# A change to a kernel

A Trainium2 kernel in raw Bass. Each change is traced through the code before it is run; then its result is given, and at the end why.

## The inputs

The reference program's inputs, by name, type and shape:

~~~text
x: float32 [3125, 128]
src: int32 [50000]
dst: int32 [50000]
edge_attr_64: float32 [50000, 64]
edge_type_6: int32 [50000]
L0_gnn_W1l: float32 [128, 128]
L0_gnn_b1: float32 [128]
L0_gnn_W1r: float32 [128, 128]
L0_gnn_W2l: float32 [128, 128]
L0_gnn_b2: float32 [128]
L0_gnn_W2r: float32 [128, 128]
L1_gnn_nw1: float32 [128, 128]
L1_gnn_nb1: float32 [128]
L1_gnn_nw2: float32 [128, 128]
L1_gnn_nb2: float32 [128]
L1_gnn_ew1: float32 [64, 128]
L1_gnn_eb1: float32 [128]
L1_gnn_ew2: float32 [128, 128]
L1_gnn_eb2: float32 [128]
L1_gnn_m0w1: float32 [384, 128]
L1_gnn_m0b1: float32 [128]
L1_gnn_m0w2: float32 [128, 128]
L1_gnn_m0b2: float32 [128]
L1_gnn_m1w1: float32 [384, 128]
L1_gnn_m1b1: float32 [128]
L1_gnn_m1w2: float32 [128, 128]
L1_gnn_m1b2: float32 [128]
L1_gnn_aw1: float32 [128, 128]
L1_gnn_ab1: float32 [128]
L1_gnn_aw2: float32 [128, 128]
L1_gnn_ab2: float32 [128]
L2_gnn_W_l: float32 [6, 128, 128]
L2_gnn_W_r: float32 [6, 128, 128]
L2_gnn_b: float32 [6, 128]
L2_gnn_emb: float32 [6, 128]
L2_gnn_gamma: float32 [128]
L2_gnn_beta: float32 [128]
L3_gnn_W: float32 [128, 128]
L3_gnn_b: float32 [128]
~~~

## The kernel

This version passes the check below. Parts that the changes do not touch are left out, as marked.

~~~python
from contextlib import ExitStack
import concourse.bass as bass
from concourse import mybir
from concourse.alu_op_type import AluOpType as ALU
F32 = mybir.dt.float32
I32 = mybir.dt.int32
ACT = mybir.ActivationFunctionType
AX_X = mybir.AxisListType.X
DVE_ENGINE = (mybir.EngineType.DVE,)
PE_ENGINE = (mybir.EngineType.PE,)
P = 128
N_NODES = 3125
N_EDGES = 50000
D = 128
D_EDGE = 64
TYPES = 6
# ... lines 17 to 23 stand in the diff
BODY = 16
HALF = BODY // 2
PAIRS = BODY // 2
ITERS = NCH // BODY
# ... lines 28 to 45 stand in the diff
        ("m0b2", D), ("m1b2", D), ("gamma", D), ("beta", D)]
def columns(parts):
    at, out = 0, {}
# ... lines 49 to 54 left out
SPREAD = ["m0b2", "m1b2", "gamma", "beta"]
def gnn_kernel(nc, src, dst, etype, x, ea, wpack, rows, out):
    ctx = ExitStack()
    with ctx:
        def sb(name, shape, dt=F32):
            return ctx.enter_context(nc.sbuf_tensor(name, shape, dt))
        def sem(name):
            return ctx.enter_context(nc.semaphore(name))
        rec_dram = nc.dram_tensor("records", (NS + EPAD - N_EDGES, REC), F32).ap()
        hb_dram = nc.dram_tensor("backward_messages", (2 * NS, HB), F32).ap()
        h1_dram = nc.dram_tensor("table_h1", (NPAD, D), F32).ap()
        uw_dram = [nc.dram_tensor(f"table_uw{m}", (NPAD, 2 * D), F32).ap() for m in range(2)]
# ... lines 67 to 73 stand in the diff
        spread = sb("bias_spread", [P, len(SPREAD), D])
        def W(name, lo=0, n=None):
            a, b = W_AT[name]
            return w_sb[:, a + lo:(a + lo + n if n else b)]
        def R(name):
            a, b = R_AT[name]
            return r_sb[0:1, a:b]
        iota128 = sb("iota128", [P, P])
        ident = sb("ident", [P, P])
        tri = sb("tri", [P, P])
        ones = sb("ones_sq", [P, P])
        iota_b = sb("iota_blocks", [P, NB])
# ... lines 86 to 92 stand in the diff
        l2_row = sb("l2_bias_row", [1, D])
        start = sb("first_chunks", [P, 2, NB])
        blkrow = sb("block_of_chunk", [1, 2, NCH], I32)
        dloc = sb("dst_local", [P, NCHX])
        sloc = sb("src_local", [P, NCHX])
        cw = sb("edge_weight", [P, NCHX])
        srcidx = sb("src_rows", [P, NCHX], I32)
        yidx = sb("y_rows", [P, NCHX], I32)
        posidx = sb("back_slots", [P, NCHX], I32)
        types1h = sb("types_onehot", [P, NCHX, TYPES])
# ... lines 103 to 108 stand in the diff
        small = sb("small", [P, 8, NB])
        ints = sb("small_ints", [P, 2, NB], I32)
        arena = sb("arena", [P, ARENA])
        top = [0]
        def take(n):
            top[0] += n
            assert top[0] <= ARENA
            return arena[:, top[0] - n:top[0]]
# ... lines 117 to 119 left out
        fld = take(4 * EC).rearrange("p (k e) -> p k e", k=4)
        tmp_f = take(3 * EC).rearrange("p (k e) -> p k e", k=3)
        rec_row = take(EC).bitcast(I32)
# ... lines 123 to 134 stand in the diff
        nA, nB, nC, nD = nodes
        gathered = take(PAIRS * 2 * 2 * D)
        gat_sb = gathered.rearrange("p (n k f) -> p n k f", n=PAIRS, k=2)
        nE = gathered[:, 0:NB * D].rearrange("p (b f) -> p b f", b=NB)
        table = take(NB * 2 * D)
# ... lines 140 to 158 stand in the diff
        consts = sem("consts")
# ... lines 160 to 178 stand in the diff
        y_out = [sem(f"y_out{h}") for h in range(8)]
# ... lines 180 to 191 left out
        S = {name: Stage(groups, taker) for name, groups, taker in [
            ("xT", GROUPS, "act"), ("aggT", GROUPS, "act"), ("h1", GROUPS, "act"), ("h1T", GROUPS, "act"),
            ("agg2T", GROUPS, "act"), ("o0", GROUPS, "dve"), ("x1T", GROUPS, "act"), ("nh", GROUPS, "act"),
            ("emb", GROUPS, "act"),
            ("uw0", TABLE_GROUPS, "act"), ("accT0", GROUPS, "act"), ("new0", GROUPS, "dve"),
            ("ah0", GROUPS, "act"), ("emb0", GROUPS, "act"),
# ... lines 198 to 212 left out
        class Linear:
            def __init__(self, name, number, rows_dram, index, counts=False, weighted=False, stored=0):
# ... lines 215 to 221 left out
                self.mm = sem(name + "_mm")
                self.added = sem(name + "_added")
        class Message:
            def __init__(self, m, stored):
# ... lines 226 to 229 left out
                self.loaded = [sem(f"m{m}_loaded{h}") for h in range(2)]
# ... lines 231 to 239 stand in the diff
                self.added = sem(f"m{m}_added")
# ... lines 241 to 246 stand in the diff
        pass_b = Linear("b", 1, h1_dram, srcidx, stored=16)
# ... lines 248 to 255 left out
        def _(sp):
# ... lines 257 to 259 left out
            sp.dma_start(w_sb[:, :], wpack).then_inc(w_in, 16)
            sp.dma_start(r_sb[:, :], rows).then_inc(w_in, 16)
            for k, name in enumerate(SPREAD):
# ... lines 263 to 295 stand in the diff
            for L in layers:
                sp.wait_ge(S[f"uw{L.m}"].out, S[f"uw{L.m}"].end)
# ... lines 298 to 312 stand in the diff
                    sp.dma_start(hb_in[:, q, :, :].rearrange("p c r -> p (c r)"),
                                 hb_by_lane[:, bass.ds(col, 4 * HB)]).then_inc(L.b_in[q], 16)
                for q in range(4):
                    load_quad(q, q * 4 * HB)
                with sp.Fori(0, LASTI) as i:
                    for q in range(4):
                        sp.wait_ge(L.b_mm, i * PAIRS + 2 * q + 2)
# ... lines 320 to 333 left out
        def _(pool):
# ... lines 335 to 347 left out
            pool.iota(pad_row, [[1, EC]], base=0, channel_multiplier=EC,
                      allow_small_or_imprecise_dtypes=True).then_inc(consts, 1)
# ... lines 350 to 373 stand in the diff
                        out=gat_sb[:, n, k, 0:wide], out_offset=None, in_=rows,
                        in_offset=bass.IndirectOffsetOnAxis(ap=gring[:, 2 * n + k:2 * n + k + 1], axis=0))\
# ... lines 376 to 431 left out
        def _(act):
            def evacuate(name, dst_t, func=ACT.Copy, bias=None):
                st = S[name]
                for g in range(GROUPS):
                    act.wait_ge(st.mm, st.mm0 + g + 1)
                    src_ps = banks[g % 4][:, 0:width(g)]
                    if bias is None:
# ... lines 439 to 444 stand in the diff
                act.wait_ge(norm_var, k + 1)
# ... lines 446 to 451 stand in the diff
            evacuate("h1T", nB)
# ... lines 453 to 457 left out
            for L in layers:
                m = L.m
                st = S[f"uw{m}"]
                for g in range(st.groups):
                    n = min(2, NB - 2 * g)
# ... lines 463 to 478 stand in the diff
                    act.wait_ge(L.sent[n], i * 32 + L.sent0)
# ... lines 480 to 492 stand in the diff
                    evacuate("emb0", nD, ACT.Identity, W("ab2"))
# ... lines 494 to 496 left out
            for b in range(NB):
                if b >= 8:
                    act.wait_ge(y_out[b % 8], 16 * (b // 8))
                for h, (lo, hi) in enumerate(((0, 4 * D), (4 * D, TYPES * D))):
                    act.wait_ge(st.mm, st.mm0 + 2 * b + h + 1)
# ... lines 502 to 510 left out
        def _(dve):
            links = [0]
            def link(ins):
                links[0] += 1
                ins.then_inc(chain, 1)
                dve.wait_ge(chain, links[0])
# ... lines 517 to 526 left out
            for key in range(2):
# ... lines 528 to 560 left out
                link(dve.scalar_tensor_tensor(out=tmp_f[:, 0, :], in0=tmp_f[:, 1, :], scalar=float(NCH),
                                              in1=tmp_f[:, 2, :], op0=ALU.mult, op1=ALU.add))
                if key == 0:
# ... lines 564 to 612 stand in the diff
            link(dve.tensor_copy(sloc[:, every], mc_i[:, 1, :]))
# ... lines 614 to 637 left out
            def linear(p):
                def hot(i, n):
                    for k in range(2):
                        col = i * BODY + (2 * n + k)
                        last = dve.tensor_scalar(onehot[:, n % 4, k, :], iota128[:, :], dloc[:, bass.ds(col, 1)],
                                                 cw[:, bass.ds(col, 1)] if p.weighted else None, ALU.is_equal,
                                                 *([ALU.mult] if p.weighted else []))
                    last.then_inc(p.onehot, 1)
# ... lines 646 to 664 left out
                dve.wait_ge(p.added, NCH)
            def message(L):
                def hot(i, n):
                    for k in range(2):
# ... lines 669 to 682 stand in the diff
                        dve.wait_ge(L.c6, i * BODY + 2 * n)
                        dve.tensor_tensor(c6, sum_ps[n % 2][:, 256:256 + 2 * TYPES].rearrange("p (k t) -> p k t", k=2),
                                          types1h[:, bass.ds(i * BODY + 2 * n, 2), :], ALU.mult).then_inc(L.c6, 1)
# ... lines 686 to 688 left out
                    if L.m == 0:
                        dve.wait_ge(L.c6, i * BODY + (2 * n + 1))
                        dve.tensor_reduce(cw[:, bass.ds(i * BODY + 2 * n, 2)], c6, AX_X, ALU.add).then_inc(L.c6, 1)
# ... lines 692 to 694 left out
                for h in range(2):
# ... lines 696 to 713 stand in the diff
                        dve.wait_ge(L.sent[k], i * 32 + (L.sent0 + 32))
                    list_half(pring, posidx, 0, i * BODY + BODY, L.pos_ready)
# ... lines 716 to 737 stand in the diff
                    add(i, PAIRS - 1, blks)
                dve.wait_ge(L.b_added, NCH)
            def norm(k, to):
# ... lines 741 to 745 left out
                dve.tensor_reduce(small[:, 1, :], nE, AX_X, ALU.add).then_inc(norm_var, 1)
# ... lines 747 to 794 left out
            dve.tensor_tensor(nC, acc[:, :, 0:D], nA, ALU.add).then_inc(ready["hT"], 1)
            dve.wait_ge(S["o3"].out, S["o3"].end)
            link(dve.tensor_tensor(nD, nD, nA, ALU.add))
            norm(4, nC).then_inc(out_done, 1)
# ... lines 799 to 814 stand in the diff
                if before >= 0:
                    last_stage = list(S.values())[before]
                    pe.wait_ge(last_stage.out, last_stage.end)
                for g in range(st.groups):
                    if g >= 4:
                        pe.wait_ge(st.out, st.out0 + g - 3)
                    emit(g, banks[g % 4]).then_inc(st.mm, 1)
# ... lines 822 to 843 left out
            def linear(p):
                with pe.Fori(0, ITERS) as i:
                    for n in range(PAIRS):
                        pe.wait_ge(p.onehot, i * PAIRS + (n + 1))
                        pe.wait_ge(p.added, i * BODY + 2 * max(n - 1, 0))
                        pe.wait_ge(p.gathered[n], i * 32 + (p.gathered0 + 32))
                        for k in range(2):
# ... lines 851 to 854 left out
                            last = pe.matmul(sum_ps[n % 2][:, k * 256:k * 256 + D], onehot[:, n % 4, k, :],
# ... lines 856 to 887 stand in the diff
                    pe.wait_ge(L.added, i * BODY + 2 * max(n - 1, 0))
                    for k in range(2):
                        if L.m == 0:
# ... lines 891 to 915 stand in the diff
                                             hb_in[:, n // 2, 2 * (n % 2) + k, :], start=True, stop=True)
                        last.then_inc(L.b_mm, 1)
# ... lines 918 to 984 left out
def kernel(**inputs):
# ... lines 986 to 989 left out
    def edge_list(v, fill):
        flat = np.full(EPAD, fill, v.dtype)
        flat[:N_EDGES] = v
# ... lines 993 to 999 stand in the diff
    for name in ("nw1", "nw2", "aw1", "aw2", "m0w2", "m1w2"):
# ... lines 1001 to 1006 left out
    for name, (lo, hi) in W_AT.items():
# ... lines 1008 to 1013 left out
    for name, (lo, hi) in R_AT.items():
# ... lines 1015 to 1017 left out
    ea = np.zeros((EPAD, D_EDGE), np.float32)
# ... lines 1019 to 1029 left out
~~~

## The check

Each version is built for the chip and then run in the instruction-level simulator with its race detector on. The run must end, and the outputs must be finite and agree with the reference within bounds. A version can fail by a data race, a semaphore race, a deadlock, NaN or inf, wrong values, a read of memory that it has not written, or a refusal by the build. The simulator fills memory that was never written with NaN and refuses most reads of bytes that still belong to an earlier tile.

## Change 1, to the kernel above

~~~diff
--- before.py
+++ after.py
@@ -17,7 +17,10 @@
 EPS = 1e-5
 NB = -(-N_NODES // P)
 NPAD = NB * P
-EC = -(-N_EDGES // P)
+SORT_GROUPS = 7
+SORT_BODY = 4 * SORT_GROUPS
+EC = -(-N_EDGES // P // SORT_BODY) * SORT_BODY
+SORT_ITERS = EC // SORT_BODY
 EPAD = EC * P
 NCH = -(-(N_EDGES + NB * (P - 1)) // P // 16) * 16
 NS = NCH * P
@@ -28,18 +31,16 @@
 LASTI = ITERS - 1
 NCHX = NCH + BODY
 FIELDS = 4
-REC = D_EDGE + FIELDS
+EW = 2 * D
+REC = EW + FIELDS
 HB = D + 2
 ACCW = D + TYPES
-PIECES = 8
-PIECE = -(-EC // PIECES)
-MCH = NCH // PIECES
 ARENA = 36800
 GROUPS = -(-NB // 4)
-assert NCH % BODY == 0 and NCH % PIECES == 0 and NCH // 4 <= P
+assert NCH % BODY == 0 and NCH // 4 <= P
 assert NCH * P >= N_EDGES + NB * (P - 1) - (P - 1)
 WEIGHTS = [("w1l", D), ("w1r", D), ("w2l", D), ("w2r", D), ("nw1", D), ("nw2", D), ("aw1", D), ("aw2", D),
-           ("ew1", D), ("ew2t", D), ("w3", D), ("m0w1", 3 * D), ("m0w2", D), ("m1w1", 3 * D), ("m1w2", D),
+           ("ewa", D), ("ewb", D), ("ew2t", D), ("w3", D), ("m0w1", 3 * D), ("m0w2", D), ("m1w1", 3 * D), ("m1w2", D),
            ("wl", TYPES * D), ("wr", TYPES * D), ("nb1", 1), ("nb2", 1), ("ab1", 1), ("ab2", 1), ("eb1", 1),
            ("eb2", 1)]
 ROWS = [("b1", D), ("b2", D), ("ab2", D), ("b3", D), ("m0b1", D), ("m1b1", D), ("lb", 2 * TYPES * D),
@@ -67,7 +68,7 @@
         y_dram = nc.dram_tensor("table_y", (NPAD * TYPES, D), F32).ap()
         x3_dram = nc.dram_tensor("table_x3", (NPAD, D), F32).ap()
         blk_dram = nc.dram_tensor("chunk_blocks", (2, NCH), I32).ap()
-        rec_by_lane = rec_dram[0:NS, :].rearrange("(p c) r -> p (c r)", p=P)
+        rec_by_lane = rec_dram[0:NS, :].rearrange("(p c) r -> p c r", p=P)
         hb_by_lane = hb_dram[0:NS, :].rearrange("(p c) r -> p (c r)", p=P)
         w_sb = sb("weights", [P, W_COLS])
         r_sb = sb("bias_rows", [1, R_COLS])
@@ -86,7 +87,7 @@
         iota_t = sb("iota_types", [P, TYPES])
         chunk_no = sb("chunk_no", [P, 4])
         eps_col = sb("eps_col", [P, 1])
-        we2 = sb("edge_to_hidden", [P, 2, 2, D])
+        we2 = sb("edge_to_hidden", [P, EW])
         wca = sb("node_to_table", [P, 2, 2, D])
         c_row = sb("hidden_bias_rows", [1, 2, D])
         wrs = sb("wr_sum", [P, D])
@@ -103,6 +104,7 @@
         invdeg = sb("inv_degree", [P, NB])
         indeg = sb("in_degree", [P, NB])
         icnt = sb("inv_type_count", [P, NB, TYPES])
+        srow = sb("sort_index_ring", [P, SORT_BODY], I32)
         gring = sb("gather_index_ring", [P, BODY], I32)
         pring = sb("scatter_index_ring", [P, BODY], I32)
         lane_row = sb("blank_slot_rows", [P, NCH])
@@ -123,12 +125,13 @@
         pad_row = take(EC)
         onehot_b = take(NB * (EC + 1)).rearrange("p (b e) -> p b e", b=NB)
         running = take(NB * (EC + 1)).rearrange("p (b e) -> p b e", b=NB)
-        staging = take(2 * PIECE * REC).rearrange("p (h e r) -> p h e r", h=2, r=REC)
-        rec_blank = arena[:, top[0]:top[0] + 26 * REC].rearrange("p (c r) -> p c r", r=REC)
-        take(26 * REC)
-        hb_blank = take(13 * HB).rearrange("p (c r) -> p c r", r=HB)
-        meta = onehot_b.rearrange("p b e -> p (b e)")[:, 0:2 * MCH * REC]\
-            .rearrange("p (h c r) -> p h c r", h=2, r=REC)
+        staging = take(SORT_BODY * REC).rearrange("p (e r) -> p e r", r=REC)
+        ea_sb = take(SORT_BODY * D_EDGE).rearrange("p (g f) -> p g f", g=SORT_GROUPS)
+        ea_t = take(2 * 2 * P).rearrange("p (n f) -> p n f", n=2)
+        hid_sb = take(2 * 4 * P).rearrange("p (n f) -> p n f", n=2)
+        rec_blank = take(REC)
+        hb_blank = take(HB)
+        meta = onehot_b.rearrange("p b e -> p (b e)")[:, 0:NCH * FIELDS].rearrange("p (c r) -> p c r", r=FIELDS)
         top[0] = 0
         acc = take(NB * ACCW).rearrange("p (b f) -> p b f", b=NB)
         nodes = [take(NB * D).rearrange("p (b f) -> p b f", b=NB) for _ in range(4)]
@@ -140,19 +143,17 @@
         lt = table.rearrange("p (b f) -> p b f", b=NB)
         y_ring = table[:, 0:8 * TYPES * D].rearrange("p (n f) -> p n f", n=8)
         onehot = take(4 * 2 * P).rearrange("p (n k f) -> p n k f", n=4, k=2)
-        ot_sb = take(2 * 2 * P).rearrange("p (n f) -> p n f", n=2)
-        eat_sb = take(2 * 2 * P).rearrange("p (n f) -> p n f", n=2)
-        hid_sb = take(2 * 2 * P).rearrange("p (n f) -> p n f", n=2)
+        ot_sb = take(4 * 2 * P).rearrange("p (n f) -> p n f", n=4)
         pre = take(2 * 2 * (2 * D + 2)).rearrange("p (n k f) -> p n k f", n=2, k=2)
         hf_sb = take(2 * 2 * D).rearrange("p (n k f) -> p n k f", n=2, k=2)
         hb_sb = take(PAIRS * 2 * HB).rearrange("p (n k f) -> p n k f", n=PAIRS, k=2)
-        rec_sb = take(2 * HALF * REC).rearrange("p (h c r) -> p h c r", h=2, r=REC)
+        e_sb = take(2 * HALF * D).rearrange("p (h c f) -> p h c f", h=2, f=D)
         hb_in = take(4 * 4 * HB).rearrange("p (q c r) -> p q c r", q=4, r=HB)
         c6 = take(2 * TYPES).rearrange("p (k t) -> p k t", k=2)
         def flat(node):
             return node.rearrange("p b f -> p (b f)")
         banks = [ctx.enter_context(nc.psum_tensor(f"bank{i}", [P, 512], F32)) for i in range(8)]
-        tr_ps, hid_ps, pre_ps, sum_ps = banks[0:2], banks[2:4], banks[4:6], banks[6:8]
+        tr_ps, pre_ps, sum_ps = banks[0:2], banks[2:6], banks[6:8]
         keys_in = sem("keys_in")
         x_in = sem("x_in")
         w_in = sem("w_in")
@@ -160,19 +161,26 @@
         const_links = sem("const_links")
         blanks = sem("blanks")
         blanks_out = sem("blanks_out")
+        hb_blanks_out = sem("hb_blanks_out")
         rank_tot = sem("rank_tot")
         rank_sum = sem("rank_sum")
         map_ready = sem("map_ready")
         map_out = sem("map_out")
         map_in = sem("map_in")
-        fields_in = [sem(f"fields_in{h}") for h in range(2)]
-        ea_in = [sem(f"ea_in{h}") for h in range(2)]
-        rec_out = [sem(f"rec_out{h}") for h in range(2)]
-        meta_in = [sem(f"meta_in{h}") for h in range(2)]
-        meta_used = sem("meta_used")
+        ranked = sem("ranked")
+        ea_in = [sem(f"ea_in{g}") for g in range(SORT_GROUPS)]
+        ea_turned = sem("ea_turned")
+        ea_turned_out = sem("ea_turned_out")
+        e_hid = sem("e_hid")
+        e_hid_out = sem("e_hid_out")
+        e_mm = sem("e_mm")
+        rec_ready = sem("rec_ready")
+        rec_out = [sem(f"rec_out{g}") for g in range(SORT_GROUPS)]
+        meta_in = sem("meta_in")
         lane_rows = sem("lane_rows")
         sort_done = sem("sort_done")
         fold_mm = sem("fold_mm")
+        folded = sem("folded")
         chain = sem("vector_chain")
         tables = sem("tables_stored")
         waits_passed = sem("waits_passed")
@@ -231,9 +239,8 @@
                 self.onehot = sem(f"m{m}_onehot")
                 self.turned = sem(f"m{m}_turned")
                 self.turned_out = sem(f"m{m}_turned_out")
-                self.hid = sem(f"m{m}_hid")
-                self.hid_out = sem(f"m{m}_hid_out")
                 self.pre = sem(f"m{m}_pre")
+                self.half = sem(f"m{m}_half_summed")
                 self.summed = sem(f"m{m}_summed")
                 self.relu = sem(f"m{m}_relu")
                 self.mm = sem(f"m{m}_mm")
@@ -241,6 +248,7 @@
                 self.c6 = sem(f"m{m}_c6")
                 self.b_in = [sem(f"b{m}_in{q}") for q in range(4)]
                 self.b_onehot = sem(f"b{m}_onehot")
+                self.b_onehot_dve = sem(f"b{m}_onehot_by_vector")
                 self.b_mm = sem(f"b{m}_mm")
                 self.b_added = sem(f"b{m}_added")
         pass_a = Linear("a", 0, x, srcidx, counts=True)
@@ -263,33 +271,32 @@
                 a, b = R_AT[name]
                 sp.dma_start(spread[:, k, :], rows[0:1, a:b].to_broadcast([P, D])).then_inc(w_in, 16)
             sp.wait_ge(blanks, 3)
-            for k in range(NCH // 26):
-                sp.dma_start(rec_by_lane[:, k * 26 * REC:(k + 1) * 26 * REC],
-                             rec_blank.rearrange("p c r -> p (c r)")).then_inc(blanks_out, 16)
-            for s in range(PIECES):
-                h, lo, hi = s % 2, s * PIECE, min((s + 1) * PIECE, EC)
-                if s >= 2:
-                    sp.wait_ge(rec_out[h], 16 * PIECE * (s // 2))
-                sp.dma_start(staging[:, h, 0:hi - lo, 0:D_EDGE],
-                             ea.rearrange("(p e) f -> p e f", p=P)[:, lo:hi, :]).then_inc(ea_in[h], 16)
-            for k in range(NCH // 13):
-                sp.dma_start(hb_by_lane[:, k * 13 * HB:(k + 1) * 13 * HB],
-                             hb_blank.rearrange("p c r -> p (c r)")).then_inc(blanks_out, 16)
+            sp.dma_start(rec_by_lane, rec_blank.unsqueeze(1).to_broadcast([P, NCH, REC])).then_inc(blanks_out, 16)
+            def load_features(g, col):
+                sp.dma_start(ea_sb[:, g, :],
+                             ea.rearrange("(p e) f -> p (e f)", p=P)[:, bass.ds(col, 4 * D_EDGE)])\
+                    .then_inc(ea_in[g], 16)
+            for g in range(SORT_GROUPS):
+                load_features(g, g * 4 * D_EDGE)
+            sp.dma_start(hb_by_lane.rearrange("p (c r) -> p c r", r=HB),
+                         hb_blank.unsqueeze(1).to_broadcast([P, NCH, HB])).then_inc(hb_blanks_out, 16)
+            with sp.Fori(0, SORT_ITERS - 1) as i:
+                for g in range(SORT_GROUPS):
+                    sp.wait_ge(ea_turned, i * SORT_GROUPS + (g + 1))
+                    load_features(g, (i + 1) * (SORT_BODY * D_EDGE) + g * 4 * D_EDGE)
             sp.wait_ge(map_ready, 2)
             for k in range(2):
                 sp.dma_start(blk_dram[k].rearrange("(q c) -> q c", c=4),
                              ints[0:NCH // 4, k, 0:4]).then_inc(map_out, 16)
             sp.wait_ge(map_out, 32)
             sp.dma_start(blkrow[0:1, :, :], blk_dram.rearrange("(a k) c -> a k c", a=1)).then_inc(map_in, 16)
-            sp.wait_ge(rec_out[0], 16 * PIECE * (PIECES // 2))
-            sp.wait_ge(rec_out[1], 16 * (EC - PIECE * (PIECES // 2)))
-            for s in range(PIECES):
-                if s >= 2:
-                    sp.wait_ge(meta_used, s - 1)
-                sp.dma_start(meta[:, s % 2, :, :].rearrange("p c r -> p (c r)"),
-                             rec_by_lane[:, s * MCH * REC:(s + 1) * MCH * REC]).then_inc(meta_in[s % 2], 16)
+            for g in range(SORT_GROUPS):
+                sp.wait_ge(rec_out[g], 64 * SORT_ITERS)
+            for k in range(4):
+                part = slice(k * NCH // 4, (k + 1) * NCH // 4)
+                sp.dma_start(meta[:, part, :], rec_by_lane[:, part, EW:REC]).then_inc(meta_in, 16)
             sp.wait_ge(sort_done, 1)
-            sp.wait_ge(blanks_out, 16 * (NCH // 26 + NCH // 13))
+            sp.wait_ge(hb_blanks_out, 16)
             sp.dma_start(nA, x.rearrange("(b p) f -> p b f", p=P)).then_inc(x_in, 16)
             sp.wait_ge(S["h1"].out, S["h1"].end)
             sp.dma_start(h1_dram.rearrange("(b p) f -> p b f", p=P), nD).then_inc(tables, 16)
@@ -298,15 +305,15 @@
                 table_v = uw_dram[L.m].rearrange("(b p) f -> p b f", p=P)
                 sp.dma_start(table_v[:, :, 0:D], lt[:, :, D:2 * D]).then_inc(tables, 16)
                 sp.dma_start(table_v[:, :, D:2 * D], lt[:, :, 0:D]).then_inc(tables, 16)
-                def load_half(h, col):
-                    sp.dma_start(rec_sb[:, h, :, :].rearrange("p c r -> p (c r)"),
-                                 rec_by_lane[:, bass.ds(col, HALF * REC)]).then_inc(L.loaded[h], 16)
+                def load_half(h, chunk):
+                    sp.dma_start(e_sb[:, h, :, :], rec_by_lane[:, bass.ds(chunk, HALF), L.m * D:(L.m + 1) * D])\
+                        .then_inc(L.loaded[h], 16)
                 for h in range(2):
-                    load_half(h, h * HALF * REC)
+                    load_half(h, h * HALF)
                 with sp.Fori(0, LASTI) as i:
                     for h in range(2):
-                        sp.wait_ge(L.turned, i * PAIRS + 4 * h + 4)
-                        load_half(h, (i + 1) * (BODY * REC) + h * HALF * REC)
+                        sp.wait_ge(L.half, i * PAIRS + (4 * h + 4))
+                        load_half(h, (i + 1) * BODY + h * HALF)
                 for n in range(PAIRS):
                     sp.wait_ge(L.sent[n], L.sent0 + PER_PASS)
                 def load_quad(q, col):
@@ -350,24 +357,24 @@
             pool.iota(lane_row[:, :], [[1, NCH]], base=NS, channel_multiplier=NCH,
                       allow_small_or_imprecise_dtypes=True).then_inc(lane_rows, 1)
             pool.wait_ge(const_links, 4)
-            pool.memset(rec_blank[:, :, D_EDGE + 1:D_EDGE + 2], -1.0).then_inc(blanks, 1)
-            pool.memset(hb_blank[:, :, D:D + 1], -1.0).then_inc(blanks, 1)
+            pool.memset(rec_blank[:, EW + 1:EW + 2], -1.0).then_inc(blanks, 1)
+            pool.memset(hb_blank[:, D:D + 1], -1.0).then_inc(blanks, 1)
             pool.affine_select(out=ident[:, :], in_=ident[:, :], compare_op=ALU.not_equal, fill=1.0,
                                base=0, pattern=[[-1, P]], channel_multiplier=1).then_inc(consts, 1)
             pool.affine_select(out=tri[:, :], in_=ones[:, :], compare_op=ALU.is_ge, fill=0.0,
                                base=-1, pattern=[[1, P]], channel_multiplier=-1).then_inc(consts, 1)
             pool.memset(small[:, 7, :], 1.0).then_inc(blanks, 1)
-            pool.wait_ge(blanks_out, 16 * (NCH // 26))
-            for s in range(PIECES):
-                h, lo, hi = s % 2, s * PIECE, min((s + 1) * PIECE, EC)
-                pool.wait_ge(fields_in[h], s // 2 + 1)
-                pool.wait_ge(ea_in[h], 16 * (s // 2 + 1))
-                for e in range(lo, hi):
-                    pool.indirect_dma_start(
-                        out=rec_dram, out_offset=bass.IndirectOffsetOnAxis(ap=rec_row[:, e:e + 1], axis=0),
-                        in_=staging[:, h, e - lo, :], in_offset=None).then_inc(rec_out[h], 16)
             def passed():
                 pool.sem_inc(waits_passed, 1)
+            pool.wait_ge(blanks_out, 16)
+            with pool.Fori(0, SORT_ITERS) as i:
+                for g in range(SORT_GROUPS):
+                    pool.wait_ge(rec_ready, i * SORT_GROUPS + (g + 1))
+                    passed()
+                    for e in range(4 * g, 4 * g + 4):
+                        pool.indirect_dma_start(
+                            out=rec_dram, out_offset=bass.IndirectOffsetOnAxis(ap=srow[:, e:e + 1], axis=0),
+                            in_=staging[:, e, :], in_offset=None).then_inc(rec_out[g], 16)
             def gather(p, rows, n, wide):
                 for k in range(2):
                     pool.indirect_dma_start(
@@ -439,6 +446,19 @@
                         act.activation(span(dst_t, g), src_ps, func).then_inc(st.out, 1)
                     else:
                         act.activation(span(dst_t, g), src_ps, func, bias=bias).then_inc(st.out, 1)
+            def onehots_by_source(L):
+                with act.Fori(0, ITERS) as i:
+                    for n in range(PAIRS):
+                        if n % 2 == 0:
+                            act.wait_ge(L.b_in[n // 2], i * 16 + 16)
+                        if n % 4 == 3:
+                            continue
+                        act.wait_ge(L.b_mm, i * PAIRS + max(n - 3, 0))
+                        for k in range(2):
+                            act.activation(ot_sb[:, n % 4, k * P:(k + 1) * P], iota128[:, :], ACT.Square, scale=-1.0,
+                                           bias=hb_in[:, n // 2, 2 * (n % 2) + k, D:D + 1])
+                        act.activation(onehot[:, n % 4, :, :].rearrange("p k f -> p (k f)"), ot_sb[:, n % 4, :],
+                                       ACT.Relu, scale=-1.0, bias=ones[:, 0:1]).then_inc(L.b_onehot, 1)
             def norm(k):
                 act.wait_ge(norm_centred, k + 1)
                 act.activation(flat(nE), flat(nD), ACT.Square).then_inc(norm_squared, 1)
@@ -446,6 +466,26 @@
                 act.activation(small[:, 2, :], small[:, 1, :], ACT.Sqrt, bias=eps_col[:, 0:1],
                                scale=1.0 / D).then_inc(norm_std, 1)
             act.wait_ge(consts, 8)
+            act.wait_ge(w_in, 16 * (2 + len(SPREAD)))
+            act.wait_ge(fold_mm, 1)
+            for m in range(2):
+                act.activation(wca[:, m, 0, :], W(f"m{m}w1", 2 * D, D), ACT.Copy)
+                act.activation(wca[:, m, 1, :], W(f"m{m}w1", 0, D), ACT.Copy)
+                act.activation(c_row[0:1, m, :], banks[1][0:1, 256 + m * D:256 + (m + 1) * D], ACT.Copy)
+            act.activation(we2[:, :], banks[1][:, 0:EW], ACT.Copy).then_inc(folded, 1)
+            def features_out(i, g):
+                act.wait_ge(ea_turned, i * SORT_GROUPS + (g + 1))
+                act.wait_ge(e_hid, i * SORT_GROUPS + max(g - 1, 0))
+                act.activation(ea_t[:, g % 2, :], banks[g % 2][:, 0:2 * P], ACT.Copy).then_inc(ea_turned_out, 1)
+            def hidden_out(i, g):
+                act.wait_ge(e_hid, i * SORT_GROUPS + (g + 1))
+                act.wait_ge(e_mm, i * SORT_GROUPS + max(g - 1, 0))
+                act.activation(hid_sb[:, g % 2, :], banks[2 + g % 2][:, :], ACT.Relu, bias=W("eb1"))\
+                    .then_inc(e_hid_out, 1)
+            with act.Fori(0, SORT_ITERS) as i:
+                for g in range(SORT_GROUPS):
+                    features_out(i, g)
+                    hidden_out(i, g)
             evacuate("xT", nB)
             evacuate("aggT", nC)
             evacuate("h1", nD, ACT.Relu)
@@ -463,16 +503,10 @@
                     act.wait_ge(st.mm, st.mm0 + g + 1)
                     act.activation(lt[:, 2 * g:2 * g + n, :].rearrange("p b f -> p (b f)"),
                                    banks[g % 4][:, 0:n * 2 * D], ACT.Copy).then_inc(st.out, 1)
-                def turned_out(i, n):
-                    act.wait_ge(L.turned, i * PAIRS + (n + 1))
-                    act.wait_ge(L.pre, i * PAIRS + max(n - 1, 0))
-                    act.activation(ot_sb[:, n % 2, :], tr_ps[n % 2][:, 0:2 * P], ACT.Copy)
-                    act.activation(eat_sb[0:D_EDGE, n % 2, :], tr_ps[n % 2][0:D_EDGE, 2 * P:4 * P], ACT.Copy)\
+                def turned_out(n, count):
+                    act.wait_ge(L.turned, count + 1)
+                    act.activation(ot_sb[:, n % 4, :], tr_ps[n % 2][:, 0:2 * P], ACT.Copy)\
                         .then_inc(L.turned_out, 1)
-                def hidden_out(i, n):
-                    act.wait_ge(L.hid, i * PAIRS + (n + 1))
-                    act.activation(hid_sb[:, n % 2, :], hid_ps[n % 2][:, 0:2 * P], ACT.Relu, bias=W("eb1"))\
-                        .then_inc(L.hid_out, 1)
                 def relu(i, n):
                     act.wait_ge(L.summed, i * PAIRS + (n + 1))
                     act.wait_ge(L.mm, i * PAIRS + max(n - 1, 0))
@@ -480,13 +514,15 @@
                     act.activation(hf_sb[:, n % 2, :, :], pre[:, n % 2, :, 0:D], ACT.Relu)
                     act.activation(hb_sb[:, n, :, :], pre[:, n % 2, :, D:2 * D + 2], ACT.Relu)\
                         .then_inc(L.relu, 1)
+                turned_out(0, 0)
                 with act.Fori(0, ITERS) as i:
                     for n in range(PAIRS):
-                        turned_out(i, n)
-                        hidden_out(i, n)
+                        act.wait_ge(L.mm, i * PAIRS + max(n - 2, 0))
+                        turned_out(n + 1, i * PAIRS + (n + 1))
                         if n:
                             relu(i, n - 1)
                     relu(i, PAIRS - 1)
+                onehots_by_source(L)
                 evacuate(f"accT{m}", nB)
                 evacuate(f"ah{m}", nB, ACT.Relu, W("ab1"))
                 if m == 0:
@@ -564,49 +600,42 @@
                     link(dve.tensor_copy(fld[:, 3, :], tmp_f[:, 0, :]))
                 else:
                     link(dve.tensor_tensor(tmp_f[:, 0, :], tmp_f[:, 0, :], pad_row, ALU.add))
-                    link(dve.tensor_copy(rec_row, tmp_f[:, 0, :]))
-            for s in range(PIECES):
-                h, lo, hi = s % 2, s * PIECE, min((s + 1) * PIECE, EC)
-                if s >= 2:
-                    dve.wait_ge(rec_out[h], 16 * PIECE * (s // 2))
-                dve.tensor_copy(staging[:, h, 0:hi - lo, D_EDGE:REC].rearrange("p e r -> p r e"),
-                                fld[:, :, lo:hi]).then_inc(fields_in[h], 1)
-                if s == 1:
-                    shape = [P, 4, NB - 1]
-                    cmp = running.rearrange("p b e -> p (b e)")[:, 0:4 * (NB - 1)].rearrange("p (c b) -> p c b", c=4)
-                    for key in range(2):
-                        link(dve.tensor_tensor(cmp, start[:, key, 1:NB].unsqueeze(1).to_broadcast(shape),
-                                               chunk_no[:, :].unsqueeze(2).to_broadcast(shape), ALU.is_le))
-                        link(dve.tensor_reduce(small[:, 0, 0:4], cmp, AX_X, ALU.add))
-                        dve.tensor_copy(ints[:, key, 0:4], small[:, 0, 0:4]).then_inc(map_ready, 1)
-                    dve.wait_ge(w_in, 16 * (2 + len(SPREAD)))
-                    for m in range(2):
-                        dve.tensor_copy(wca[:, m, 0, :], W(f"m{m}w1", 2 * D, D))
-                        dve.tensor_copy(wca[:, m, 1, :], W(f"m{m}w1", 0, D))
-                        dve.wait_ge(fold_mm, m + 1)
-                        dve.tensor_copy(we2[:, m, :, :],
-                                        banks[2 + m][:, 0:D].unsqueeze(1).to_broadcast([P, 2, D]))
-                        dve.tensor_tensor(c_row[0:1, m, :], banks[2 + m][0:1, 256:256 + D], R(f"m{m}b1"), ALU.add)
-                    dve.tensor_reduce(wrs[:, :], W("wr").rearrange("p (t f) -> p f t", t=TYPES), AX_X, ALU.add)
-                    link(dve.tensor_reduce(l2_row[0:1, :], R("lb").rearrange("p (t f) -> p f t", t=2 * TYPES),
-                                           AX_X, ALU.add))
-                    link(dve.memset(cw[:, :], 0.0))
-                    link(dve.memset(yidx[:, :], 0))
-                    link(dve.memset(srcidx[:, :], 0))
-                    link(dve.memset(posidx[:, :], 0))
-                    link(dve.memset(dloc[:, :], -1.0))
-                    link(dve.memset(sloc[:, :], 0.0))
+                    dve.tensor_copy(rec_row, tmp_f[:, 0, :]).then_inc(ranked, 1)
+                    dve.wait_ge(ranked, 1)
+            with dve.Fori(0, SORT_ITERS) as i:
+                for g in range(SORT_GROUPS):
+                    dve.wait_ge(rec_out[g], i * 64)
+                    dve.tensor_copy(srow[:, 4 * g:4 * g + 4], rec_row[:, bass.ds(i * SORT_BODY + 4 * g, 4)])
+                    dve.tensor_copy(staging[:, 4 * g:4 * g + 4, EW:REC].rearrange("p e r -> p r e"),
+                                    fld[:, :, bass.ds(i * SORT_BODY + 4 * g, 4)])
+                    dve.wait_ge(e_mm, i * SORT_GROUPS + (g + 1))
+                    for k in range(2):
+                        last = dve.tensor_copy(staging[:, 4 * g + k:4 * g + 4:2, 0:EW],
+                                               banks[4 + 2 * (g % 2) + k][:, :].rearrange("p (e f) -> p e f", e=2))
+                    last.then_inc(rec_ready, 1)
+            shape = [P, 4, NB - 1]
+            cmp = running.rearrange("p b e -> p (b e)")[:, 0:4 * (NB - 1)].rearrange("p (c b) -> p c b", c=4)
+            for key in range(2):
+                link(dve.tensor_tensor(cmp, start[:, key, 1:NB].unsqueeze(1).to_broadcast(shape),
+                                       chunk_no[:, :].unsqueeze(2).to_broadcast(shape), ALU.is_le))
+                link(dve.tensor_reduce(small[:, 0, 0:4], cmp, AX_X, ALU.add))
+                dve.tensor_copy(ints[:, key, 0:4], small[:, 0, 0:4]).then_inc(map_ready, 1)
+            dve.tensor_reduce(wrs[:, :], W("wr").rearrange("p (t f) -> p f t", t=TYPES), AX_X, ALU.add)
+            dve.tensor_reduce(l2_row[0:1, :], R("lb").rearrange("p (t f) -> p f t", t=2 * TYPES), AX_X, ALU.add)
+            dve.memset(cw[:, :], 0.0)
+            dve.memset(yidx[:, :], 0)
+            dve.memset(srcidx[:, :], 0)
+            dve.memset(posidx[:, :], 0)
+            dve.memset(dloc[:, :], -1.0)
+            link(dve.memset(sloc[:, :], 0.0))
             mc_i = running.rearrange("p b e -> p (b e)")[:, 0:2 * NCH].bitcast(I32).rearrange("p (k c) -> p k c", k=2)
             mc_f = running.rearrange("p b e -> p (b e)")[:, 2 * NCH:5 * NCH].rearrange("p (k c) -> p k c", k=3)
-            for s in range(PIECES):
-                part = slice(s * MCH, (s + 1) * MCH)
-                dve.wait_ge(meta_in[s % 2], 16 * (s // 2 + 1))
-                fields = meta[:, s % 2, :, D_EDGE:REC].rearrange("p c r -> p r c")
-                dve.tensor_copy(mc_f[:, 0, part], fields[:, 0, :])
-                dve.tensor_copy(dloc[:, part], fields[:, 1, :])
-                dve.tensor_copy(mc_f[:, 1, part], fields[:, 2, :])
-                dve.tensor_copy(mc_f[:, 2, part], fields[:, 3, :]).then_inc(meta_used, 1)
-            dve.wait_ge(meta_used, PIECES)
+            dve.wait_ge(meta_in, 64)
+            fields = meta.rearrange("p c r -> p r c")
+            dve.tensor_copy(mc_f[:, 0, :], fields[:, 0, :])
+            dve.tensor_copy(dloc[:, 0:NCH], fields[:, 1, :])
+            dve.tensor_copy(mc_f[:, 1, :], fields[:, 2, :])
+            link(dve.tensor_copy(mc_f[:, 2, :], fields[:, 3, :]))
             every = slice(0, NCH)
             link(dve.tensor_copy(srcidx[:, every], mc_f[:, 0, :]))
             link(dve.tensor_scalar(mc_i[:, 1, :], srcidx[:, every], P - 1, None, ALU.bitwise_and))
@@ -669,14 +698,23 @@
                         last = dve.tensor_scalar(onehot[:, n % 4, k, :], iota128[:, :],
                                                  dloc[:, bass.ds(i * BODY + (2 * n + k), 1)], None, ALU.is_equal)
                     last.then_inc(L.onehot, 1)
-                def total(i, n):
-                    dve.wait_ge(L.pre, i * PAIRS + (n + 1))
+                def half_total(i, n):
+                    if n % 4 == 0:
+                        dve.wait_ge(L.loaded[n // 4], i * 16 + 16)
                     dve.wait_ge(L.gathered[n], i * 32 + (L.gathered0 + 32))
                     dve.wait_ge(L.relu, i * PAIRS + max(n - 1, 0))
                     dve.tensor_copy(pre[:, n % 2, :, 2 * D], sloc[:, bass.ds(i * BODY + 2 * n, 2)])
-                    dve.tensor_tensor(pre[:, n % 2, :, 0:2 * D],
-                                      pre_ps[n % 2][:, :].rearrange("p (k f) -> p k f", k=2),
-                                      gat_sb[:, n, :, :], ALU.add).then_inc(L.summed, 1)
+                    c = 2 * (n % 4)
+                    dve.tensor_tensor(pre[:, n % 2, :, 0:2 * D].rearrange("p k (d f) -> p k d f", d=2),
+                                      gat_sb[:, n, :, :].rearrange("p k (d f) -> p k d f", d=2),
+                                      e_sb[:, n // 4, c:c + 2, :].unsqueeze(2).to_broadcast([P, 2, 2, D]),
+                                      ALU.add).then_inc(L.half, 1)
+                def total(i, n):
+                    dve.wait_ge(L.half, i * PAIRS + (n + 1))
+                    dve.wait_ge(L.pre, i * PAIRS + (n + 1))
+                    dve.tensor_tensor(pre[:, n % 2, :, 0:2 * D], pre[:, n % 2, :, 0:2 * D],
+                                      pre_ps[n % 4][:, :].rearrange("p (k f) -> p k f", k=2),
+                                      ALU.add).then_inc(L.summed, 1)
                 def add(i, n, blks):
                     dve.wait_ge(L.mm, i * PAIRS + (n + 1))
                     if L.m == 0:
@@ -696,18 +734,22 @@
                     list_half(gring, srcidx, h, h * HALF, L.idx_ready)
                 list_half(pring, posidx, 0, 0, L.pos_ready)
                 hot(0, 0)
+                hot(0, 1)
                 with dve.Fori(0, ITERS) as i:
                     blks = block_numbers(1, i)
+                    half_total(i, 0)
                     for n in range(PAIRS):
                         total(i, n)
                         if n:
                             add(i, n - 1, blks)
+                        if n < PAIRS - 1:
+                            half_total(i, n + 1)
                         if n == 4:
                             list_half(gring, srcidx, 0, i * BODY + BODY, L.idx_ready)
                             for k in range(4, PAIRS):
                                 dve.wait_ge(L.sent[k], i * 32 + L.sent0)
                             list_half(pring, posidx, 1, i * BODY + HALF, L.pos_ready)
-                        hot(i, n + 1)
+                        hot(i, n + 2)
                     add(i, PAIRS - 1, blks)
                     list_half(gring, srcidx, 1, i * BODY + (BODY + HALF), L.idx_ready)
                     for k in range(4):
@@ -716,22 +758,20 @@
                 dve.wait_ge(L.added, NCH)
             def backward(L):
                 def hot(i, n):
-                    if n % 2 == 0:
-                        dve.wait_ge(L.b_in[n // 2], i * 16 + 16)
+                    dve.wait_ge(L.b_in[n // 2], i * 16 + 16)
                     for k in range(2):
                         last = dve.tensor_scalar(onehot[:, n % 4, k, :], iota128[:, :],
                                                  hb_in[:, n // 2, 2 * (n % 2) + k, D:D + 1], None, ALU.is_equal)
-                    last.then_inc(L.b_onehot, 1)
+                    last.then_inc(L.b_onehot_dve, 1)
                 def add(i, n, blks):
                     dve.wait_ge(L.b_mm, i * PAIRS + (n + 1))
                     for k in range(2):
                         add_chunk(L.b_added, i * BODY + (2 * n + k), blks[2 * n + k], HB,
                                   sum_ps[n % 2][:, k * 256:k * 256 + HB])
                 with dve.Fori(0, ITERS) as i:
-                    hot(i, 0)
                     blks = block_numbers(0, i)
                     for n in range(PAIRS):
-                        if n < PAIRS - 1:
+                        if n % 4 == 2:
                             hot(i, n + 1)
                         if n:
                             add(i, n - 1, blks)
@@ -799,16 +839,55 @@
         @block.tensor
         def _(pe):
             pe.wait_ge(consts, 8)
+            pe.wait_ge(w_in, 16 * (2 + len(SPREAD)))
+            for m in range(2):
+                w1b = W(f"m{m}w1", D, D)
+                pe.matmul(banks[1][:, m * D:(m + 1) * D], W("ew2t"), w1b, start=True, stop=True)
+                row = banks[1][0:1, 256 + m * D:256 + (m + 1) * D]
+                pe.matmul(row, W("eb2"), w1b, start=True, stop=False)
+                last = pe.matmul(row, ones[0:1, 0:1], R(f"m{m}b1"), start=False, stop=True)
+            last.then_inc(fold_mm, 1)
             for key in range(2):
                 pe.wait_ge(rank_tot, key + 1)
                 pe.matmul(banks[0][:, 0:NB], tri[:, :], small[:, 0, :], start=True, stop=True)
                 pe.matmul(banks[0][:, 64:64 + NB], ones[:, :], small[:, 0, :], start=True, stop=True)\
                     .then_inc(rank_sum, 1)
-            pe.wait_ge(w_in, 16 * (2 + len(SPREAD)))
-            for m in range(2):
-                pe.matmul(banks[2 + m][:, 0:D], W("ew2t"), W(f"m{m}w1", D, D), start=True, stop=True)
-                pe.matmul(banks[2 + m][0:1, 256:256 + D], W("eb2"), W(f"m{m}w1", D, D), start=True, stop=True)\
-                    .then_inc(fold_mm, 1)
+            pe.wait_ge(ranked, 1)
+            pe.wait_ge(folded, 1)
+            def features(i, g):
+                pe.wait_ge(ea_in[g], i * 16 + 16)
+                pe.wait_ge(ea_turned_out, i * SORT_GROUPS + max(g - 1, 0))
+                for k in range(2):
+                    last = pe.transpose(banks[g % 2][:, k * P:(k + 1) * P],
+                                        ea_sb[:, g, k * 2 * D_EDGE:(k + 1) * 2 * D_EDGE], ident[:, :])
+                last.then_inc(ea_turned, 1)
+            def hidden(i, g):
+                pe.wait_ge(ea_turned_out, i * SORT_GROUPS + (g + 1))
+                pe.wait_ge(e_hid_out, i * SORT_GROUPS + max(g - 1, 0))
+                pe.matmul(banks[2 + g % 2][:, 0:2 * P], W("ewa"), ea_t[:, g % 2, :], start=True, stop=True)
+                pe.matmul(banks[2 + g % 2][:, 2 * P:4 * P], W("ewb"), ea_t[:, g % 2, :], start=True, stop=True)\
+                    .then_inc(e_hid, 1)
+            def own_part(i, g):
+                pe.wait_ge(e_hid_out, i * SORT_GROUPS + (g + 1))
+                pe.wait_ge(rec_ready, i * SORT_GROUPS + max(g - 1, 0))
+                for k in range(2):
+                    for j in range(2):
+                        last = pe.matmul(banks[4 + 2 * (g % 2) + k][:, j * EW:(j + 1) * EW],
+                                         hid_sb[:, g % 2, (2 * k + j) * P:(2 * k + j + 1) * P], we2[:, :],
+                                         start=True, stop=True)
+                last.then_inc(e_mm, 1)
+            def sort_body(i, prev):
+                for g in range(SORT_GROUPS):
+                    features(i, g)
+                    if g:
+                        own_part(i, g - 1)
+                    elif prev is not None:
+                        own_part(prev, SORT_GROUPS - 1)
+                    hidden(i, g)
+            sort_body(0, None)
+            with pe.Fori(0, SORT_ITERS - 1) as j:
+                sort_body(j + 1, j)
+            own_part(SORT_ITERS - 1, SORT_GROUPS - 1)
             def groups(name, emit):
                 st = S[name]
                 before = list(S).index(name) - 1
@@ -856,32 +935,21 @@
                                              gat_sb[:, n, k, 0:D], start=True, stop=True)
                         last.then_inc(p.mm, 1)
             def message(L):
-                def turned(i, n):
-                    pe.wait_ge(L.onehot, i * PAIRS + (n + 1))
-                    pe.wait_ge(L.turned_out, i * PAIRS + max(n - 1, 0))
-                    if n % 4 == 0:
-                        pe.wait_ge(L.loaded[n // 4], i * 16 + 16)
+                def turned(n, count):
+                    pe.wait_ge(L.onehot, count + 1)
+                    if n:
+                        pe.wait_ge(L.turned_out, count - 1)
                     for k in range(2):
-                        pe.transpose(tr_ps[n % 2][:, k * P:(k + 1) * P], onehot[:, n % 4, k, :], ident[:, :])
+                        last = pe.transpose(tr_ps[n % 2][:, k * P:(k + 1) * P], onehot[:, n % 4, k, :], ident[:, :])
+                    last.then_inc(L.turned, 1)
+                def local_part(i, n, blks):
+                    pe.wait_ge(L.turned_out, i * PAIRS + (n + 1))
+                    pe.wait_ge(L.summed, i * PAIRS + max(n - 3, 0))
                     for k in range(2):
-                        last = pe.transpose(tr_ps[n % 2][0:D_EDGE, (2 + k) * P:(3 + k) * P],
-                                            rec_sb[:, n // 4, 2 * (n % 4) + k, 0:D_EDGE], ident[:, :])
-                    last.then_inc(L.turned, 1)
-                def hidden(i, n):
-                    pe.wait_ge(L.turned_out, i * PAIRS + (n + 1))
-                    pe.wait_ge(L.hid_out, i * PAIRS + max(n - 1, 0))
-                    pe.matmul(hid_ps[n % 2][:, 0:2 * P], W("ew1")[0:D_EDGE, :], eat_sb[0:D_EDGE, n % 2, :],
-                              start=True, stop=True).then_inc(L.hid, 1)
-                def before_relu(i, n, blks):
-                    pe.wait_ge(L.hid_out, i * PAIRS + (n + 1))
-                    pe.wait_ge(L.summed, i * PAIRS + max(n - 1, 0))
-                    for k in range(2):
-                        o = pre_ps[n % 2][:, k * 2 * D:(k + 1) * 2 * D]
-                        pe.matmul(o, hid_sb[:, n % 2, k * P:(k + 1) * P],
-                                  we2[:, L.m, :, :].rearrange("p a f -> p (a f)"), start=True, stop=False)
-                        last = pe.matmul(o, ot_sb[:, n % 2, k * P:(k + 1) * P],
+                        last = pe.matmul(pre_ps[n % 4][:, k * 2 * D:(k + 1) * 2 * D],
+                                         ot_sb[:, n % 4, k * P:(k + 1) * P],
                                          lt[:, bass.ds(blks[2 * n + k], 1), :].rearrange("p a f -> p (a f)"),
-                                         start=False, stop=True)
+                                         start=True, stop=True)
                     last.then_inc(L.pre, 1)
                 def sums(i, n, blks):
                     pe.wait_ge(L.relu, i * PAIRS + (n + 1))
@@ -891,25 +959,28 @@
                             if k == 0:
                                 pe.wait_ge(L.c6, i * BODY + 2 * max(n - 1, 0))
                             pe.matmul(sum_ps[n % 2][:, 256 + k * TYPES:256 + (k + 1) * TYPES],
-                                      ot_sb[:, n % 2, k * P:(k + 1) * P],
+                                      ot_sb[:, n % 4, k * P:(k + 1) * P],
                                       icnt[:, bass.ds(blks[2 * n + k], 1), :].rearrange("p a t -> p (a t)"),
                                       start=True, stop=True)
                         last = pe.matmul(sum_ps[n % 2][:, k * D:(k + 1) * D], onehot[:, n % 4, k, :],
                                          hf_sb[:, n % 2, k, :], start=True, stop=True)
                     last.then_inc(L.mm, 1)
+                turned(0, 0)
                 with pe.Fori(0, ITERS) as i:
                     blks = block_numbers(1, i)
                     for n in range(PAIRS):
-                        turned(i, n)
-                        hidden(i, n)
-                        before_relu(i, n, blks)
+                        turned(n + 1, i * PAIRS + (n + 1))
+                        local_part(i, n, blks)
                         if n:
                             sums(i, n - 1, blks)
                     sums(i, PAIRS - 1, blks)
             def backward(L):
                 with pe.Fori(0, ITERS) as i:
                     for n in range(PAIRS):
-                        pe.wait_ge(L.b_onehot, i * PAIRS + (n + 1))
+                        if n % 4 == 3:
+                            pe.wait_ge(L.b_onehot_dve, i * 2 + (n // 4 + 1))
+                        else:
+                            pe.wait_ge(L.b_onehot, i * (PAIRS - 2) + (n - n // 4 + 1))
                         pe.wait_ge(L.b_added, i * BODY + 2 * max(n - 1, 0))
                         for k in range(2):
                             last = pe.matmul(sum_ps[n % 2][:, k * 256:k * 256 + HB], onehot[:, n % 4, k, :],
@@ -993,7 +1064,8 @@
         return flat.reshape(P, EC)
     parts = {
         "w1l": a["L0_gnn_W1l"].T, "w1r": a["L0_gnn_W1r"].T, "w2l": a["L0_gnn_W2l"].T, "w2r": a["L0_gnn_W2r"].T,
-        "ew1": a["L1_gnn_ew1"], "ew2t": a["L1_gnn_ew2"].T, "w3": a["L3_gnn_W"].T,
+        "ewa": a["L1_gnn_ew1"], "ewb": np.concatenate([np.zeros_like(a["L1_gnn_ew1"]), a["L1_gnn_ew1"]]),
+        "ew2t": a["L1_gnn_ew2"].T, "w3": a["L3_gnn_W"].T,
         "wl": a["L2_gnn_W_l"].transpose(1, 0, 2).reshape(D, TYPES * D),
         "wr": a["L2_gnn_W_r"].transpose(1, 0, 2).reshape(D, TYPES * D),
     }
~~~

### Trace

1. Hunks in order.
 - Constants: EC = 392, SORT_GROUPS = 7, SORT_BODY = 28, SORT_ITERS = 14, REC = 260; `ewa`/`ewb` replace `ew1`.
 - `rec_by_lane` becomes 3-D; `we2` is [P, 256]; `srow` is new.
 - First arena: `staging`, `ea_sb`, `ea_t`, `hid_sb`, one-row blanks, small `meta`. Second arena: `ot_sb` with 4 slots, `e_sb`; `hid_sb`, `eat_sb` and `rec_sb` leave.
 - PSUM: `tr_ps` banks 0-1, `pre_ps` 2-5, `sum_ps` 6-7.
 - Semaphores for the sort pipeline, `half` and `b_onehot_dve`.
 - SP: broadcast blanks, feature loads, meta in four DMAs, `load_half` of `e_sb`.
 - Pool: looped scatter.
 - ACT: fold copies, sort evacuation, `onehots_by_source`, new `turned_out`.
 - DVE: sort loop, `half_total`/`total`, backward one-hots only for n%4 == 3.
 - PE: fold, sort matmuls, earlier `turned`, `local_part`, backward waits.
 - Host: weight parts.

2. Space. NCH = 416. The second arena sums to 3350 + 12800 + 4096 + 6400 + 1024 + 1024 + 1032 + 512 + 2080 + 2048 + 2080 + 12 = 36458 floats, which is 145832 bytes against 147200. The printed part of the first arena is 1568+1176+392+392+9825+9825+7280+1792+512+1024+260+130 = 34176, plus lines 117-119, which are left out; that total cannot be formed.

3. Do the sort's edges keep their order? Transpose k stacks edges 2k and 2k+1. `ewa` yields e0,e2 and `ewb` yields e1,e3, so the `hid_sb` blocks are e0,e2,e1,e3. Block 2k+j goes to bank 4+2(g%2)+k, half j, and DVE stores it at column 4g+k+2j. These match: k=0 gives 0,2 and k=1 gives 1,3. Zeros under `ewa` rest on the packing of left-out lines.

4. Sort slots with an odd group count. Groups 6 and 0 of adjacent bodies share a parity. `features(i,0)` waits `ea_turned_out` >= 7i, so group 6 is out; g=1 waits 7i, g=2 waits 7i+1. `hidden` and `own_part` have the same form with `e_hid_out` and `rec_ready`. At the seam, PE issues `own_part(prev,6)` before `hidden(i,0)`, and ACT's `hidden_out(i,0)` waits `e_mm` >= 7i, which that call supplies. No cycle appears. SP reloads `ea_sb` after `ea_turned`; the last column is 13*1792 + 1536 + 256 = 25088, exactly the row.

5. Scatter. DVE refills after `rec_out[g]` >= 64i, four DMAs of 16 each; the total 896 equals `64 * SORT_ITERS`. `meta_in` is awaited at 64. The removed DVE wait on `w_in` is replaced through PE: `e_mm` follows PE's `w_in` wait. The fold row opens with start=True and closes with stop=True before the next opens, and PE waits `folded` before it reuses bank 1.

6. Message, DVE side. `half_total` writes `pre[n%2]` after relu >= 8i+n-1, so pair n-2 is consumed. The in-place `total` reads what `half_total` wrote, and `dve.wait_ge(L.half, i * PAIRS + (n + 1))` orders that same-engine dependence. SP reloads `e_sb` at half >= 8i+4h+4. `ot_sb` slot (n+1)%4 waits mm >= 8i+n-2, covering pair n-3. One-hots number 2 + 208 = 210, and PE asks for at most 209, so no starvation.

7. Backward one-hots: counts. ACT makes six per body, DVE two. PE waits 6i + (n - n//4 + 1): 1,2,3 for n = 0,1,2 and 4,5,6 for n = 4,5,6. DVE's are 2i+1 and 2i+2. They agree. Values agree as well: relu(1 - (s - j)^2) is 1 only at j = s, and s = -1 gives none.

8. Backward one-hots: order inside ACT. For n = 0 the lines are two `act.activation(ot_sb[:, n % 4, k * P:(k + 1) * P], iota128..., ACT.Square, ...)` and directly behind them `act.activation(onehot[...], ot_sb[:, n % 4, :], ACT.Relu, ...)`. Does anything make the Relu wait for the Squares? The Squares increment nothing, and no `act.wait_ge` stands between. The Relu reads exactly the 256 columns just written. ScalarE's queue is strict FIFO, but issue order is not completion. The Trainium skill's Vector page reports that back-to-back instructions without a semaphore read stale data on the same engine, including a ScalarE accumulator output used as the next scale; it does not measure this plain stream case on ScalarE. This kernel itself puts semaphores on such links: `link` on DVE, `L.half` in step 6, and ACT's norm waits `norm_var` and marks `norm_squared`. Here no line closes the dependence, on every pair and iteration. It is an unordered read after write.

9. Same function against other engines. On the first body `b_mm` >= 0 holds for n = 0, 1, 2, so only `b_in` guards these first uses of the slots. It follows `sent`, which follows relu 207 of the message. Relu 207 waits mm >= 206, so `sums` of pair 206 (onehot slot 2, and `ot_sb` slot 2 when m is 0) has no printed order before ACT rewrites slot 2. DVE's surplus `hot(i, 9)`, number 210, writes slot 1 after `total(i,7)` and no printed wait asks for 210. Earlier DVE made all backward one-hots, after its own adds, so the change exposes this. Pool's body is left out, so an extra order through it cannot be excluded.

10. Removed waits on PE. The old `turned` waited `L.loaded[0]`, and SP issued that load only after `S[uw].end`. The new `turned(0,0)` writes bank 0 after only onehot >= 1. TABLE_GROUPS is presumably 13, whose last group also lies in bank 0 and is read by ACT. Lines 822-843 and 918-984 are left out and might hold a wait, so this stays a possible bank conflict.

11. Backward slot 3: `hot(i,3)` follows the previous body's adds and `hot(i,7)` follows add of n=4, so PE has finished with the slot. That part holds.

12. Weighing. The sort pipeline's arithmetic and waits close. The missing ScalarE wait between Square and Relu is visible in full and present on every schedule; the slot reuse at the message/backward seam and the bank 0 reuse are further unordered accesses, the last being met first if no hidden wait covers it. All are the same kind of failure, so a data race is forecast, with some doubt because the detector may count in-order ScalarE instructions as ordered.

Verdict before the run: it fails with a data race (chance of passing: 17 in 100).

### Result

The version failed with a data race.

~~~text
RaceCondition: Single-core race (core 0)
READ(arena) without proper synchronization with prior op WRITE(arena) which is Activation instruction #900, but this READ is only synchronized with Activation instructions through #899.
Prior Instruction I-2098 : ACT Activation wait:S[b0_mm]>=R[Activation_tmp_2095] out=[dt.float32@arena_set+27670:[[36800, 128], [1, 128]]] in=[dt.float32@iota128_set:[[128, 128], [1, 128]], dt.float32@arena_set+34494:[[36800, 128], [1, 1]], -1, 0] func=ActivationFunctionType.Square 
Current Instruction I-2100 : ACT Activation out=[dt.float32@arena_set+26646:[[36800, 128], [1, 256]]] in=[dt.float32@arena_set+27670:[[36800, 128], [1, 256]], dt.float32@ones_sq_set:[[128, 128], [1, 1]], -1, 0] func=ActivationFunctionType.Relu  update:S[b0_onehot]++1
Prior Instruction Traceback:
  File 
~~~

## Trying a fix

Step 8 found it: I-2098 (#900) is the first `ACT.Square`, I-2100 the `ACT.Relu` reading its columns at arena 27670, synchronized only through #899. The Squares need a completion count that ACT awaits. Step 9's seam on the same slots also needs a wait. The traceback is cut.

~~~diff
--- before.py
+++ after.py
@@ -448,4 +448,5 @@
                         act.activation(span(dst_t, g), src_ps, func, bias=bias).then_inc(st.out, 1)
             def onehots_by_source(L):
+                act.wait_ge(L.added, NCH)
                 with act.Fori(0, ITERS) as i:
                     for n in range(PAIRS):
@@ -456,6 +457,8 @@
                         act.wait_ge(L.b_mm, i * PAIRS + max(n - 3, 0))
                         for k in range(2):
-                            act.activation(ot_sb[:, n % 4, k * P:(k + 1) * P], iota128[:, :], ACT.Square, scale=-1.0,
-                                           bias=hb_in[:, n // 2, 2 * (n % 2) + k, D:D + 1])
+                            last = act.activation(ot_sb[:, n % 4, k * P:(k + 1) * P], iota128[:, :], ACT.Square,
+                                                  scale=-1.0, bias=hb_in[:, n // 2, 2 * (n % 2) + k, D:D + 1])
+                        last.then_inc(L.b_onehot, 1)
+                        act.wait_ge(L.b_onehot, i * (2 * (PAIRS - 2)) + (2 * (n - n // 4) + 1))
                         act.activation(onehot[:, n % 4, :, :].rearrange("p k f -> p (k f)"), ot_sb[:, n % 4, :],
                                        ACT.Relu, scale=-1.0, bias=ones[:, 0:1]).then_inc(L.b_onehot, 1)
@@ -981,5 +984,5 @@
                             pe.wait_ge(L.b_onehot_dve, i * 2 + (n // 4 + 1))
                         else:
-                            pe.wait_ge(L.b_onehot, i * (PAIRS - 2) + (n - n // 4 + 1))
+                            pe.wait_ge(L.b_onehot, i * (2 * (PAIRS - 2)) + 2 * (n - n // 4 + 1))
                         pe.wait_ge(L.b_added, i * BODY + 2 * max(n - 1, 0))
                         for k in range(2):
~~~

The second Square and the Relu each add one to `b_onehot`: twelve per body. ACT waits for the odd count, PE for the even one. `L.added` at 416 follows the last `mm` and one-hot 210, so it closes the seam without a cycle. No semaphore or space is added. The remaining risk is a later fault, such as bank 0 in message 1 or something in left-out lines. Chance of passing: 82 in 100.

The patched version passed the check.

The run confirms that the increment on the second Square, ACT's odd-count wait and PE's doubled counts pass the check; nothing was run on a chip. The patch cures the fault. ACT now waits between each pair's Squares and its Relu, and it holds all backward Squares until the message's last add. The `L.added` wait stands before both reported instructions and so cannot order one after the other. No run tested the two parts of the patch apart.

## Why change 1 failed

The deciding rule, which the simulator's message applies, is that issue order on ScalarE or VectorE does not order a read after a write on the same engine; the read needs a wait that proves the write complete, such as one on a count that the write, or a later compute instruction on the writing engine, raises, or an explicit drain. The patch uses the second form for the reported write: the first Square raises nothing, and the count comes from the second. Before the change no such link existed here: DVE made each backward one-hot with one `tensor_scalar` straight from `iota128` and `hb_in`, with no scratch buffer between.

The Trainium skill's VectorE page measures stale same-engine reads on VectorE and for a ScalarE accumulator output used as the next `scale`, with no semaphore between the two instructions. This kernel was not run on a chip, so harm from its stream read on ScalarE is inferred.

The trace in hindsight. Step 8 decided it. One phrase there is false: "on every pair and iteration". `if n % 4 == 3: continue` leaves ACT six of eight pairs per body. Its example from ACT's `norm` does not fit either: DVE increments `norm_var`, so that wait is between two engines and is not a same-engine link.

The counts in steps 2 to 7 recompute. Step 3 leaned on the left-out `ewa` packing.

Step 9's seam faults are not what the message names. The patched version adds `act.wait_ge(L.added, NCH)`. DVE's last message add follows both the last `L.mm` increment and its one-hot 210, so this wait orders both; whether the seam would have been reported was not run.

Step 10 rested on left-out lines and a presumed TABLE_GROUPS. The patched version leaves `turned(0, 0)` as it was and passes with the race detector on. So step 12 went too far when it listed the bank 0 reuse flatly among the unordered accesses: no run reports it, and whether a left-out line orders it cannot be told from the printed code. Step 12's doubt about in-order ScalarE instructions is settled for this detector.

To carry over. When a one-instruction computation becomes two chained instructions on ScalarE or VectorE through a scratch buffer, look for an explicit drain between them, or for a wait before the second that proves the first complete, such as one on a count raised by the first, or by a compute instruction of that engine after it. Where work moves to another engine, also check which waits of the old engine guarded the reused slots.
